# A change to a kernel

A Trainium2 kernel in raw Bass. Each change is traced through the code before it is run; then its result is given, and at the end why.

## The inputs

The reference program's inputs, by name, type and shape:

~~~text
x: float32 [16, 64, 256]
ctx_1024: float32 [16, 1601, 256]
L0_xattn_Wq: float32 [256, 256]
L0_xattn_bq: float32 [256]
L0_xattn_Wk: float32 [256, 256]
L0_xattn_bk: float32 [256]
L0_xattn_Wv: float32 [256, 256]
L0_xattn_bv: float32 [256]
L0_xattn_Wo: float32 [256, 256]
L0_xattn_bo: float32 [256]
L0_attn_weight_q: float32 [256, 256]
L0_attn_weight_k: float32 [256, 256]
L0_attn_weight_v: float32 [256, 256]
L0_attn_theta: float32 [256]
L0_ffn_in_proj_w: float32 [768, 256]
L0_ffn_in_proj_b: float32 [768]
L0_ffn_out_proj_w: float32 [256, 256]
L0_ffn_out_proj_b: float32 [256]
L0_ffn_ln1_g: float32 [256]
L0_ffn_ln1_b: float32 [256]
L0_ffn_ln2_g: float32 [256]
L0_ffn_ln2_b: float32 [256]
L0_ffn_wg: float32 [256, 8]
L0_ffn_w1: float32 [8, 256, 1024]
L0_ffn_b1: float32 [8, 1024]
L0_ffn_w2: float32 [8, 1024, 256]
L0_ffn_b2: float32 [8, 256]
L1_xattn_norm_w: float32 [256]
L1_xattn_norm_b: float32 [256]
L1_xattn_norm1_w: float32 [256]
L1_xattn_norm1_b: float32 [256]
L1_xattn_Wq: float32 [256, 256]
L1_xattn_bq: float32 [256]
L1_xattn_Wk: float32 [256, 256]
L1_xattn_bk: float32 [256]
L1_xattn_Wv: float32 [256, 256]
L1_xattn_bv: float32 [256]
L1_xattn_Wo: float32 [256, 256]
L1_xattn_bo: float32 [256]
L1_attn_input_weights: float32 [256, 256]
L1_attn_xis: float32 [256]
L1_attn_proj_matrix: float32 [256, 256]
L1_ffn_q_node_w: float32 [15, 256]
L1_ffn_q_node_b: float32 [15]
L1_ffn_q_w1: float32 [16, 256, 64]
L1_ffn_q_b1: float32 [16, 64]
L1_ffn_q_w2: float32 [16, 64, 256]
L1_ffn_q_b2: float32 [16, 256]
L1_ffn_k_node_w: float32 [15, 256]
L1_ffn_k_node_b: float32 [15]
L1_ffn_k_w1: float32 [16, 256, 64]
L1_ffn_k_b1: float32 [16, 64]
L1_ffn_k_w2: float32 [16, 64, 256]
L1_ffn_k_b2: float32 [16, 256]
L1_ffn_v_node_w: float32 [15, 256]
L1_ffn_v_node_b: float32 [15]
L1_ffn_v_w1: float32 [16, 256, 64]
L1_ffn_v_b1: float32 [16, 64]
L1_ffn_v_w2: float32 [16, 64, 256]
L1_ffn_v_b2: float32 [16, 256]
~~~

## The kernel

This version passes the check below. Parts that the changes do not touch are left out, as marked.

~~~python
from contextlib import ExitStack
import concourse.bass as bass
import numpy as np
# ... lines 4 to 9 stand in the diff
B, L, D = 16, 64, 256
S = 1601
P = 128
N = B * L
NT = N // P
KD = D // P
NC = -(-S // P)
SL = S - (NC - 1) * P
SW = -(-S // 4)
QUARTERS = [(i * SW, min(SW, S - i * SW)) for i in range(4)]
# ... lines 20 to 26 left out
H1, HD1 = 16, 16
NLEAF, NNODE, DEPTH, TREES = 16, 15, 4, 3
HALF = N // 2
# ... lines 30 to 58 left out
class Core:
    def __init__(self, nc, ctx):
        self.nc, self.sig = nc, None
        self.psum = ctx.enter_context(nc.psum_tensor("psum", [P, 8, 512], F32))
        self.params, self.packs = {}, {}
    def tensor(self, ctx, name, shape, dt=F32):
        return ctx.enter_context(self.nc.sbuf_tensor(name, shape, dt))
    def phase(self, build, *args):
        self.sig = Signals(self.nc)
        build(self, *args)
        self.sig.close()
    def load_pack(self, ctx, pack):
        tile = self.tensor(ctx, pack, [P, WIDTH[pack]])
        self.packs[pack] = tile
        at = 0
# ... lines 74 to 77 left out
    def p(self, name):
        return self.params[name]
    def w(self, name):
        return self.params[name].rearrange("p (k n) -> p k n", k=KD)
def natural(dram):
    return dram.rearrange("(t b) l d -> (b l) t d", t=NT)
def norm_vector(dve, sig, tag, scratch, src, dst, ready=(), gain=None, shift=None):
    stats, moments, var, std, rstd = scratch
    for s, v in ready:
        dve.wait_ge(s, v)
    for t in range(NT):
        dve.bn_stats(stats[:, t, :], src[:, t, :]).then_inc(sig(f"{tag}_stats"), 1)
    for t in range(NT):
        dve.wait_ge(sig(f"{tag}_stats"), t + 1)
        dve.bn_aggr(moments[:, t, :], stats[:, t, :]).then_inc(sig(f"{tag}_moments"), 1)
    dve.wait_ge(sig(f"{tag}_moments"), NT)
    dve.tensor_scalar(var[:, :], moments[:, :, 1], EPS, None, ALU.add).then_inc(sig(f"{tag}_var"), 1)
    dve.wait_ge(sig(f"{tag}_std"), 1)
    dve.reciprocal(rstd[:, :], std[:, :]).then_inc(sig(f"{tag}_rstd"), 1)
    dve.wait_ge(sig(f"{tag}_rstd"), 1)
    for t in range(NT):
        dve.tensor_scalar(dst[:, t, :], src[:, t, :], moments[:, t, 0:1], rstd[:, t:t + 1],
                          ALU.subtract, ALU.mult).then_inc(sig(f"{tag}_out"), 1)
    if gain is not None:
        dve.wait_ge(sig(f"{tag}_out"), NT)
        for t in range(NT):
            dve.tensor_tensor(dst[:, t, :], dst[:, t, :], gain, ALU.mult).then_inc(sig(f"{tag}_gained"), 1)
        for t in range(NT):
            dve.wait_ge(sig(f"{tag}_gained"), t + 1)
            dve.tensor_tensor(dst[:, t, :], dst[:, t, :], shift, ALU.add).then_inc(sig(f"{tag}_shifted"), 1)
# ... lines 108 to 110 left out
def turn_tensor(pe, core, tag, src, first, ready, free=()):
    for s, v in free:
        pe.wait_ge(s, v)
    for c in range(2):
        for s, each in ready:
            pe.wait_ge(s, 4 * (c + 1) if each else 1)
        for k in range(KD):
            for j in range(4):
                last = pe.transpose(core.psum[:, first + 2 * c + k, j * P:(j + 1) * P],
                                    src[:, 4 * c + j, k * P:(k + 1) * P], core.p("ident"))
            last.then_inc(core.sig(f"{tag}_ps"), 1)
# ... lines 122 to 125 left out
def turn_scalar(act, core, tag, dst, first, group=False):
    for c in range(2):
        act.wait_ge(core.sig(f"{tag}_ps"), 2 * c + 1)
        out, bank = dst[:, 0, c * HALF:(c + 1) * HALF], core.psum[:, first + 2 * c, :]
        if group:
            out, bank = by_group(dst, 0, c), grouped(bank)
        act.activation(out, bank, ACT.Copy).then_inc(core.sig(f"{tag}_a"), 1)
def turn_vector(dve, core, tag, dst, first, group=False):
    for c in range(2):
        dve.wait_ge(core.sig(f"{tag}_ps"), 2 * c + 2)
        out, bank = dst[:, 1, c * HALF:(c + 1) * HALF], core.psum[:, first + 2 * c + 1, :]
        if group:
            out, bank = by_group(dst, 1, c), grouped(bank)
        dve.tensor_copy(out, bank).then_inc(core.sig(f"{tag}_d"), 1)
def project_tensor(pe, core, tag, weight, src, first, src_tag, free=(), ready=()):
# ... lines 141 to 150 left out
def project_scalar(act, core, tag, dst, first, bias=None, scale=1.0):
    for c in range(2):
        act.wait_ge(core.sig(f"{tag}_ps"), 2 * c + 1)
        b = 0.0 if bias is None else bias[:, 0:1]
        act.activation(dst[:, 0, c * HALF:(c + 1) * HALF], core.psum[:, first + 2 * c, :],
                       ACT.Identity, bias=b, scale=scale).then_inc(core.sig(f"{tag}_a"), 1)
def project_vector(dve, core, tag, dst, first, bias, op=ALU.add):
    for c in range(2):
        dve.wait_ge(core.sig(f"{tag}_ps"), 2 * c + 2)
        dve.tensor_scalar(dst[:, 1, c * HALF:(c + 1) * HALF], core.psum[:, first + 2 * c + 1, :],
                          bias[:, 1:2], None, op).then_inc(core.sig(f"{tag}_d"), 1)
def both(sig, tag, v=2):
    return [(sig(f"{tag}_a"), v), (sig(f"{tag}_d"), v)]
def rows_tensor(pe, core, tag, src, weight, first, waits):
# ... lines 165 to 179 left out
def phase_topk_read(core, x, drams, cstats):
    nc, sig, ps = core.nc, core.sig, core.psum
    with ExitStack() as ctx:
# ... lines 183 to 200 left out
        fence = core.tensor(ctx, "a_fence", [P, 1])
# ... lines 202 to 205 left out
        T_BANK, V_BANK = 4, 6
        @block.sync
        def _(sp):
            sp.dma_start(x[:, :, :], natural(drams["x"])).then_inc(sig("a_x_in"), 16)
            sp.dma_start(core.packs["pk"][:, :], drams["pk"]).then_inc(sig("ident_in"), 16)
            sp.dma_start(params[:, :], drams["pa"]).then_inc(sig("a_params_in"), 16)
            def load(i, u, turn):
                for j in range(2):
                    at = bass.ds(4 * i + 2 * u + j, 1)
                    if turn is not None:
                        sp.wait_ge(sig("a_scores_ps"), 8 * i + 4 * u - 4)
                    sp.dma_start(cT[:, u, j, :, :], ctxT[at].rearrange("b (k p) s -> p (b k) s", p=P))\
                      .then_inc(sig(f"a_cT_in{u}{j}"), 16)
                for j in range(2):
                    at = bass.ds(4 * i + 2 * u + j, 1)
                    if turn is not None:
                        sp.wait_ge(sig("a_pair_read"), 2 * i + u - 1)
                        sp.wait_ge(sig("a_pair_stats"), 2 * i + u - 1)
# ... lines 224 to 299 left out
        def _(act):
# ... lines 301 to 306 left out
            def gather(i, u, first=False):
# ... lines 308 to 311 left out
                for c, (s0, w) in enumerate(QUARTERS):
                    act.wait_ge(sig("a_scores_ps"), 4 * n + c + 1)
                    act.activation(scores[:, u, s0:s0 + w], ps[:, c, 0:w], ACT.Identity,
                                   bias=pair_c[:, u:u + 1], scale=D ** -0.5).then_inc(sig("a_scores"), 1)
# ... lines 316 to 323 left out
            def take(i, u, first=False):
# ... lines 325 to 337 left out
                act.activation(read[:, bass.ds(2 * i + u, 1), :].rearrange("p a d -> p (a d)"),
                               ps[:, V_BANK, 0:D], ACT.Copy, scale=inv[:, u:u + 1]).then_inc(sig("a_read"), 1)
# ... lines 340 to 355 left out
        def _(dve):
# ... lines 357 to 367 left out
            def pair_inputs(i, u):
                t = 2 * i + u
                dve.tensor_copy(pair_c[:, u:u + 1], qbk[:, bass.ds(t, 1)]).then_inc(sig("a_pair_c"), 1)
                dve.wait_ge(sig("a_pair_c"), t + 1)
                dve.tensor_copy(pair_q[:, u, :, :], keyqT[:, :, bass.ds(t * P, P)]).then_inc(sig("a_pair_q"), 1)
            def choose(i, u, first=False):
                n = 2 * i + u
                dve.wait_ge(sig("a_scores"), 4 * n + 4)
                for r in range(TOPK // 8):
                    src = scores[:, u, :] if r == 0 else left[:, :]
# ... lines 378 to 380 left out
                    dve.max(best[:, r, :], src).then_inc(sig("a_best"), 1)
# ... lines 382 to 386 left out
                    dve.match_replace(left[:, :], best[:, r, :], src, LOWEST).then_inc(sig("a_left"), 1)
# ... lines 388 to 425 left out
def phase_retention(core, x, drams):
    nc, sig, ps = core.nc, core.sig, core.psum
    with ExitStack() as ctx:
# ... lines 429 to 439 left out
        def _(sp):
            sp.dma_start(params[:, :], drams["pb0"]).then_inc(sig("b_params_in"), 16)
# ... lines 442 to 464 left out
        def _(act):
# ... lines 466 to 472 left out
            for i in range(NT // 2):
                act.wait_ge(sig("b_v_ps"), i + 1)
                act.activation(v[:, 2 * i:2 * i + 2, :], two(ps[:, 4 + i, :]), ACT.Copy).then_inc(sig("b_v"), 1)
        @block.vector
        def _(dve):
# ... lines 478 to 483 left out
            for i in range(2):
                dve.wait_ge(sig("b_sT_ps"), i + 1)
                dve.tensor_tensor(sT[:, 4 * i:4 * i + 4, :], ps[:, i, :].rearrange("p (t n) -> p t n", t=4), decay,
                                  ALU.mult).then_inc(sig("b_sT"), 1)
# ... lines 488 to 503 left out
def phase_mha(core, x, y1, w1, w2, drams):
    nc, sig, ps = core.nc, core.sig, core.psum
    G, J = 8, 8
    with ExitStack() as ctx:
# ... lines 508 to 520 left out
        probT = core.tensor(ctx, "m_probT", [P, 2, H0, P])
# ... lines 522 to 528 left out
        def _(sp):
            sp.dma_start(params[:, :], drams["pb1"]).then_inc(sig("m_params_in"), 16)
# ... lines 531 to 582 left out
        def _(act):
# ... lines 584 to 592 left out
            for g in range(G):
# ... lines 594 to 596 left out
                act.activation(probT[:, g % 2, :, :], ps[:, 4 + g % 2, :], ACT.Copy).then_inc(sig("m_probT"), 1)
                act.wait_ge(sig("m_oT_ps"), g + 1)
                act.activation(group(oT, g)[:, 0, :, :], ps[:, 6 + g % 2, 0:P].rearrange("p (l j) -> p l j", j=J),
                               ACT.Copy).then_inc(sig("m_oT_a"), 1)
            norm_scalar(act, sig, "m_ln2", scratch2)
        @block.vector
        def _(dve):
# ... lines 604 to 612 left out
            mask = core.p("mha_mask").unsqueeze(1).broadcast_to([P, 2, 2 * P])
            def masked(g):
                u = g % 2
                dve.wait_ge(sig("m_s_ps"), g + 1)
                dve.scalar_tensor_tensor(s[:, u, :, :].rearrange("p (r m) n -> p r (m n)", r=2),
                                         ps[:, 2 * u:2 * u + 2, 0:2 * P],
                                         HD0 ** -0.5, mask, ALU.mult, ALU.add).then_inc(sig("m_s"), 1)
# ... lines 620 to 661 left out
def phase_experts(core, x, y1, w1, w2, drams):
    nc, sig, ps = core.nc, core.sig, core.psum
    with ExitStack() as ctx:
# ... lines 665 to 682 left out
        def _(sp):
            sp.dma_start(params[:, :], drams["pc"]).then_inc(sig("c_params_in"), 16)
            with sp.Fori(1, E // 2) as i:
                for u in range(2):
                    sp.wait_ge(sig("c_y_ps"), 2 * i + u - 1)
# ... lines 688 to 773 left out
        def _(dve):
# ... lines 775 to 790 left out
            dve.tensor_tensor(tmp[:, :, :], logit[:, :, :], wide(col[:, 2, :]), ALU.subtract).then_inc(sig("c_less"), 1)
# ... lines 792 to 814 left out
            def hidden(i, u, first=False):
# ... lines 816 to 818 left out
                for q in range(2):
                    dve.wait_ge(sig("c_hT_ps"), 2 * n + q + 1)
                    bias = b1[:, bass.ds(n, 1), 4 * q:4 * q + 4].rearrange("p a f -> p (a f)")
                    dve.tensor_tensor(hT[:, u, 4 * q:4 * q + 4, :], ps[:, q, :].rearrange("p (f n) -> p f n", f=4),
                                      bias.unsqueeze(2).broadcast_to([P, 4, CAP]), ALU.add).then_inc(sig("c_hT"), 1)
            def output(i, u):
                n = 2 * i + u
                dve.wait_ge(sig("c_y_ps"), n + 1)
                at = bass.ds(n, 1)
                dve.tensor_tensor(y[:, at, :].rearrange("p a d -> p (a d)"), ps[:, 2 + u, 0:D],
                                  b2[:, at, :].rearrange("p a d -> p (a d)"), ALU.add).then_inc(sig("c_y"), 1)
# ... lines 830 to 838 left out
            for t in range(NT):
                dve.wait_ge(sig("c_back_ps"), t // 2 + 1)
                dve.scalar_tensor_tensor(y2[:, t, :], ps[:, 4 + t // 2, (t % 2) * D:(t % 2 + 1) * D], gate[:, t:t + 1],
                                         y1[:, t, :], ALU.mult, ALU.add).then_inc(sig("c_y2"), 1)
            norm_vector(dve, sig, "c_ln", scratch, y2, y2, [(sig("c_y2"), NT)], core.p("ln2_g"), core.p("ln2_b"))
            for t in range(NT):
                dve.wait_ge(sig("c_ln_shifted"), t + 1)
                dve.tensor_tensor(x[:, t, :], x[:, t, :], y2[:, t, :], ALU.add).then_inc(sig("c_x"), 1)
# ... lines 847 to 856 stand in the diff
        mean = core.tensor(ctx, "d_mean", [P, B * NC])
        rstd = core.tensor(ctx, "d_rstd", [P, B * NC])
        diff = core.tensor(ctx, "d_diff", [P, B * NC])
        wk = core.tensor(ctx, "d_wk", [P, KD, D])
        wv = core.tensor(ctx, "d_wv", [P, KD, D])
# ... lines 862 to 874 stand in the diff
        negmax = core.tensor(ctx, "d_negmax", [P, 2])
        sums = core.tensor(ctx, "d_sums", [P, 2, 4, 4])
        total = core.tensor(ctx, "d_total", [P, 4])
        inv = core.tensor(ctx, "d_inv", [P, 4])
        invw = core.tensor(ctx, "d_invw", [P, P])
# ... lines 880 to 889 stand in the diff
        outT = OT
        block = ctx.enter_context(nc.Block())
        def mixed_pair(f):
            return mixed[:, :, 2 * f:2 * f + 2, :].rearrange("p h r d -> p r h d")
        def bank_pair(f):
            return ps[0:B * QL, f, :].rearrange("p (r h d) -> p r h d", r=2, h=H1)
# ... lines 896 to 903 left out
        def wait(eng, name, value):
            if not (isinstance(value, int) and value <= 0):
                eng.wait_ge(sig(name), value)
        @block.sync
        def _(sp):
            sp.dma_start(params[:, :], drams["pd"]).then_inc(sig("d_params_in"), 16)
            def load(b, u):
                sp.dma_start(rowsN[:, u, :, :], drams["ctx_rows"][bass.ds(b, 1)].rearrange("b (c p) d -> p (b c) d", p=P))\
                  .then_inc(sig(f"d_rows_in{u}"), 16)
            load(0, 0)
            load(1, 1)
# ... lines 915 to 921 stand in the diff
            for q in range(QL):
                sp.dma_start(drams["mixed"].rearrange("b (h q) d -> q b h d", q=QL)[q],
# ... lines 924 to 937 stand in the diff
                last.then_inc(sig("d_moments"), 1)
                pool.wait_ge(sig("d_moments"), b + 1)
                pool.tensor_tensor(fence[:, 1:2], mean[:, 0:1], mean[:, 0:1], ALU.add)
                for c in range(NC):
                    pool.tensor_scalar(rowsN[:, u, c, :], rowsN[:, u, c, :], moments[:, u, 0, c:c + 1],
                                       moments[:, u, 1, c:c + 1], ALU.subtract, ALU.mult).then_inc(sig("d_normed"), 1)
            def spread_queries(i, u, first=False):
# ... lines 945 to 962 stand in the diff
                for u in range(2):
                    normalise(i, u)
                    spread_queries(i, u)
        @block.tensor
        def _(pe):
            pe.wait_ge(sig("d_params_in"), 16)
            for w, col in (("l1_wk", 0), ("l1_wv", 2)):
                for m in range(KD):
                    for k in range(KD):
# ... lines 972 to 999 stand in the diff
                                             wv[:, k, :], start=(k == 0), stop=(k == KD - 1))
                last.then_inc(sig("d_fill_ps"), 1)
# ... lines 1002 to 1030 stand in the diff
                    for g in range(4):
                        f = m * P + 32 * g
                        last = pe.matmul(ps[32 * g:32 * g + 32, V_BANK, m * P:(m + 1) * P], val[0:w, u, c, f:f + 32],
                                         probT[0:w, g, c, :], start=(c == 0), stop=(c == NC - 1),
                                         tile_position=(0, 32 * g))
                last.then_inc(sig("d_weigh_ps"), 1)
                wait(pe, "d_invw", quad + 1)
                pe.matmul(ps[:, V_BANK, 2 * P + m * P:3 * P + m * P], invw[:, :], core.p("ident"), start=True,
                          stop=True).then_inc(sig("d_invT_ps"), 1)
            def batch(i, u, fills=True):
                nxt = (i, 1) if u == 0 else (i + 1, 0)
                for p in range(PAIRS):
                    if p + 1 < PAIRS:
                        score(i, u, p + 1)
                    elif fills:
                        score(*nxt, 0)
                    these = list(SLOT_FILLS[p]) if fills else []
                    for t in range(4):
                        turn(i, u, p, t)
# ... lines 1050 to 1056 stand in the diff
                fill(0, 0, n)
            turn_tensor(pe, core, "d_natT", nat, 0, [(sig("d_ln1_shifted"), True)])
            project_tensor(pe, core, "d_QT", core.w("l1_wq"), natT, 0, "d_natT", ready=both(sig, "d_natT"))
            for s, n in both(sig, "d_QT"):
                pe.wait_ge(s, n)
            score(0, 0, 0)
            batches(pe, batch, lambda: batch(B // 2 - 1, 1, fills=False))
            pe.wait_ge(sig("d_out"), 2)
            for r in range(HD1):
                for m in range(KD):
                    last = pe.transpose(ps[0:B * QL, r // 2, (r % 2) * D + m * P:(r % 2) * D + (m + 1) * P],
# ... lines 1068 to 1074 stand in the diff
            act.wait_ge(sig("d_rowvar"), 1)
            act.activation(diff[:, :], rstd[:, :], ACT.Sqrt).then_inc(sig("d_rowstd"), 1)
            norm_scalar(act, sig, "d_ln0", scratch)
# ... lines 1078 to 1103 stand in the diff
                act.activation(exps[:, p % 2, s0:s0 + w], ps[:, c, 0:w], ACT.Exp, bias=negmax[:, p % 2:p % 2 + 1],
                               accum_out=sums[:, p // 4, p % 4, c:c + 1]).then_inc(sig("d_exps"), 1)
            def batch(i, u, fills=True):
                nxt = (i, 1) if u == 0 else (i + 1, 0)
                for p in range(PAIRS):
                    these = list(SLOT_FILLS[p]) if fills else []
                    for t in range(4):
                        if p + 1 < PAIRS:
                            exp(i, u, p + 1, t)
                        elif fills:
                            exp(*nxt, 0, t)
# ... lines 1115 to 1121 stand in the diff
            project_scalar(act, core, "d_QT", QT, 0, core.p("l1_bq"))
            for c in range(4):
                exp(0, 0, 0, c)
            batches(act, batch, lambda: batch(B // 2 - 1, 1, fills=False))
            for f in range(0, HD1 // 2, 2):
                act.wait_ge(sig("d_mixed_ps"), f + 1)
                act.activation(mixed_pair(f), bank_pair(f), ACT.Copy).then_inc(sig("d_mixed_a"), 1)
# ... lines 1129 to 1131 left out
        def _(dve):
# ... lines 1133 to 1149 left out
            for dst, w in ((wk, "l1_wk"), (wv, "l1_wv")):
                for k in range(KD):
                    dve.tensor_scalar(dst[:, k, :], core.w(w)[:, k, :], core.p("n_wcol")[:, k:k + 1], None, ALU.mult)\
                       .then_inc(sig("d_weights"), 1)
            dve.wait_ge(sig("d_shift_ps"), 1)
            dve.tensor_tensor(bk[:, :], ps[:, V_BANK, 0:2], core.p("l1_bk"), ALU.add).then_inc(sig("d_shift"), 1)
            dve.tensor_tensor(bv[:, :], ps[:, V_BANK, 2:4], core.p("l1_bv"), ALU.add).then_inc(sig("d_shift"), 1)
# ... lines 1157 to 1167 stand in the diff
                wait(dve, "d_exps", 4 * (n - 1))
                dve.tensor_reduce(negmax[:, p % 2:p % 2 + 1], top[:, p % 2, :], X, ALU.max, negate=True)\
                   .then_inc(sig("d_negmax"), 1)
            def take_turn(i, u, p, t):
                n = PAIRS * (2 * i + u) + p
                if t == 0 and p % 4 == 0:
                    wait(dve, "d_weigh_ps", 2 * (2 * i + u) + p // 4)
                wait(dve, "d_probT_ps", 4 * n + t + 1)
# ... lines 1176 to 1184 stand in the diff
                dve.tensor_reduce(total[:, :], sums[:, m, :, :], X, ALU.add).then_inc(sig("d_total"), 1)
                wait(dve, "d_total", quad + 1)
                dve.reciprocal(inv[:, :], total[:, :]).then_inc(sig("d_inv"), 1)
                wait(dve, "d_inv", quad + 1)
                dve.tensor_copy(invw[:, :].rearrange("p (g n) -> p g n", g=4),
                                inv[:, :].unsqueeze(2).broadcast_to([P, 4, 32])).then_inc(sig("d_invw"), 1)
            def take_heads(i, u, m):
                b = 2 * i + u
                quad = 2 * b + m
                wait(dve, "d_invT_ps", quad + 1)
                dve.tensor_copy(invT[:, :], ps[:, V_BANK, 2 * P + m * P:3 * P + m * P]).then_inc(sig("d_invT"), 1)
                wait(dve, "d_invT", quad + 1)
                dve.tensor_tensor(on[:, :], ps[:, V_BANK, m * P:(m + 1) * P], invT[:, :], ALU.mult)\
                   .then_inc(sig("d_weighed"), 1)
                wait(dve, "d_weighed", quad + 1)
                dve.tensor_scalar(even[:, :], on[:, 0:L], core.p("parity")[:, 0:1], None, ALU.mult)\
                   .then_inc(sig("d_even"), 1)
                wait(dve, "d_even", quad + 1)
                dve.scalar_tensor_tensor(OT[:, m, bass.ds(b * L, L)], on[:, L:2 * L], core.p("parity")[:, 1:2],
                                         even[:, :], ALU.mult, ALU.add).then_inc(sig("d_OT"), 1)
            def batch(i, u, fills=True):
                nxt = (i, 1) if u == 0 else (i + 1, 0)
                for p in range(PAIRS):
                    if p + 1 < PAIRS:
                        top_of(i, u, p + 1)
                    elif fills:
                        top_of(*nxt, 0)
                    if p % 4 == 3:
# ... lines 1213 to 1220 stand in the diff
            for m in range(KD):
                dve.scalar_tensor_tensor(OT[:, m, :], OT[:, m, :], bv[:, m:m + 1], QT[:, m, :], ALU.add, ALU.add)\
                   .then_inc(sig("d_out"), 1)
# ... lines 1224 to 1230 stand in the diff
            for i in range(NT // 2):
                dve.wait_ge(sig("d_proj_ps"), i + 1)
                dve.wait_ge(sig("d_res"), 2 * i + 2)
                dve.tensor_tensor(res[:, 2 * i:2 * i + 2, :], two(ps[:, i, :]), res[:, 2 * i:2 * i + 2, :], ALU.add)\
                   .then_inc(sig("d_sum"), 1)
                dve.wait_ge(sig("d_sum"), i + 1)
                dve.tensor_tensor(x[:, 2 * i:2 * i + 2, :], x[:, 2 * i:2 * i + 2, :], res[:, 2 * i:2 * i + 2, :], ALU.add)\
                   .then_inc(sig("d_x"), 1)
def phase_features(core, x, drams):
    nc, sig, ps = core.nc, core.sig, core.psum
    with ExitStack() as ctx:
# ... lines 1242 to 1248 left out
        half = core.tensor(ctx, "e_half", [P, D])
# ... lines 1250 to 1254 left out
        def _(sp):
            sp.dma_start(params[:, :], drams["pe"]).then_inc(sig("e_params_in"), 16)
# ... lines 1257 to 1264 left out
        def _(pe):
# ... lines 1266 to 1272 left out
            for c in range(2):
# ... lines 1274 to 1276 left out
                cols = slice(c * HALF, (c + 1) * HALF)
                for m in range(KD):
                    exponent(pe, 4 + 2 * c + m, m, xnT[:, :, cols], sqT[:, :, cols], HALF).then_inc(sig("e_exp_ps"), 1)
# ... lines 1280 to 1295 left out
        def _(dve):
            dve.wait_ge(sig("e_params_in"), 16)
            ab = core.p("rf_ab")
            dve.tensor_tensor(half[:, :], ab, ab, ALU.mult).then_inc(sig("e_absq"), 1)
            dve.wait_ge(sig("e_absq"), 1)
            dve.tensor_scalar(half[:, :], half[:, :], -0.5, None, ALU.mult).then_inc(sig("e_half"), 1)
            for k in range(KD):
                dve.tensor_tensor(gw[:, k, :], core.w("rf_gsT")[:, k, :], ab, ALU.mult).then_inc(sig("e_gw"), 1)
            dve.tensor_tensor(wsqT[:, :, :], core.w("rf_iwT"), core.w("rf_iwT"), ALU.mult).then_inc(sig("e_wsqT"), 1)
            norm_vector(dve, sig, "e_ln", scratch, x, xn)
            dve.wait_ge(sig("e_amp"), 1)
            dve.tensor_scalar(amp[:, 1, :], amp[:, 0, :], 256.0 ** -0.5, None, ALU.mult).then_inc(sig("e_amp2"), 1)
# ... lines 1308 to 1313 left out
            for c in range(2):
                for s, n in both(sig, "e_xnT", c + 1):
                    dve.wait_ge(s, n)
                cols = slice(c * HALF, (c + 1) * HALF)
                dve.tensor_tensor(sqT[:, :, cols], xnT[:, :, cols], xnT[:, :, cols], ALU.mult).then_inc(sig("e_sqT"), 1)
            for i in range(4):
                cols = slice((i // 2) * HALF, (i // 2 + 1) * HALF)
                dve.wait_ge(sig("e_feats_raw"), i + 1)
                dve.tensor_scalar(feats[:, i % 2, cols], feats[:, i % 2, cols], amp[:, 1, i % 2:i % 2 + 1], None,
                                  ALU.mult).then_inc(sig("e_feats"), 1)
# ... lines 1324 to 1327 left out
def phase_trees(core, x, drams):
    nc, sig, ps = core.nc, core.sig, core.psum
    HC = 8
    with ExitStack() as ctx:
# ... lines 1332 to 1342 left out
        own = core.tensor(ctx, "f_own", [P, 2, HALF])
# ... lines 1344 to 1348 left out
        probT = core.tensor(ctx, "f_probT", [P, NT, P])
# ... lines 1350 to 1360 left out
        def _(sp):
            sp.dma_start(params[:, :], drams["pf"]).then_inc(sig("f_params_in"), 16)
        @block.tensor
        def _(pe):
# ... lines 1365 to 1387 left out
            def first(n):
                j, c, h = work[n]
                cols = slice(c * HALF, (c + 1) * HALF)
# ... lines 1391 to 1399 left out
            def second(n):
                j, c, h = work[n]
                cols = slice(c * HALF, (c + 1) * HALF)
# ... lines 1403 to 1444 left out
        def _(act):
# ... lines 1446 to 1450 left out
            for j in range(TREES):
                for c in range(2):
                    cols = slice(c * HALF, (c + 1) * HALF)
                    act.wait_ge(sig("f_leafT"), 2 * j + c + 1)
                    act.activation(leafB[:, j, cols], leafT[:, j, cols], ACT.Copy).then_inc(sig("f_leafB"), 1)
# ... lines 1456 to 1466 left out
            for i in range(NT // 2):
                act.wait_ge(sig("f_val_ps"), i + 1)
                act.activation(val[:, 2 * i:2 * i + 2, :], two(ps[:, i, :]), ACT.Copy).then_inc(sig("f_val"), 1)
# ... lines 1470 to 1472 left out
            for i in range(2):
                act.wait_ge(sig("f_probT_ps"), i + 1)
                act.activation(probT[:, 4 * i:4 * i + 4, :], ps[:, 6 + i, :], ACT.Copy).then_inc(sig("f_probT"), 1)
        @block.vector
        def _(dve):
# ... lines 1478 to 1517 left out
            mask = core.p("pair_mask").unsqueeze(1).broadcast_to([P, 4, P])
            for i in range(2):
                bank = ps[:, 4 + i, :].rearrange("p (t n) -> p t n", t=4)
# ... lines 1521 to 1546 left out
        core = Core(nc, ctx)
# ... lines 1548 to 1562 left out
def store(core, x, out):
    sig = core.sig
    with ExitStack() as ctx:
        block = ctx.enter_context(core.nc.Block())
        @block.sync
        def _(sp):
            sp.dma_start(out, x[:, :, :]).then_inc(sig("x_out"), 16)
            sp.wait_ge(sig("x_out"), 16)
# ... lines 1571 to 1576 left out
def lay_out(a):
# ... lines 1578 to 1614 left out
    v["n1_w"], v["n1_b"] = rows(a["L1_xattn_norm1_w"]), rows(a["L1_xattn_norm1_b"])
    for n in "qkvo":
        v[f"l1_w{n}"] = halves(a[f"L1_xattn_W{n}"])
# ... lines 1618 to 1624 stand in the diff
    v["rf_ab"], v["rf_abcol"] = rows(a["L1_attn_xis"]), column(a["L1_attn_xis"])
    trees = "qkv"
    v["ff_nodes"] = halves(np.concatenate([a[f"L1_ffn_{n}_node_w"] for n in trees]).T)
    v["ff_nodeb"] = rows(np.concatenate([a[f"L1_ffn_{n}_node_b"] for n in trees]))
    v["ff_w1"] = np.concatenate([halves(a[f"L1_ffn_{n}_w1"].transpose(1, 0, 2).reshape(D, -1)) for n in trees], 1)
    v["ff_w2"] = np.concatenate([a[f"L1_ffn_{n}_w2"].reshape(8, P, D).transpose(1, 0, 2).reshape(P, -1)
# ... lines 1631 to 1640 left out
    for pack, parts in PACKS.items():
        for name, n in parts:
            assert v[name].shape == (P, n), (name, v[name].shape)
        packed[pack] = np.ascontiguousarray(np.concatenate([v[name] for name, _ in parts], 1))
    ctx = a["ctx_1024"]
    padded = np.zeros((B, NC * P, D), ctx.dtype)
    padded[:, 0:S] = ctx
    packed["ctx_rows"] = padded
    packed["ctxT"] = np.ascontiguousarray(ctx.transpose(0, 2, 1))
    packed["x"] = a["x"]
    packed["moe_w1"] = a["L0_ffn_w1"]
    packed["moe_w2"] = a["L0_ffn_w2"]
    return packed
STOP = 6
def kernel(**inputs):
    import concourse.bacc as _bacc
    from concourse.bass_utils import run_bass_kernel_spmd as _run
    nc = _bacc.Bacc("TRN2", target_bir_lowering=False, num_devices=1)
    arrays = lay_out({k: np.asarray(v) for k, v in inputs.items()})
    drams = {}
    for name, a in arrays.items():
        arrays[name] = np.ascontiguousarray(a)
        drams[name] = nc.dram_tensor(name + "_dram", a.shape, mybir.dt.from_np(a.dtype), kind="ExternalInput").ap()
    out = nc.dram_tensor("out_dram", (B, L, D), F32, kind="ExternalOutput").ap()
    drams["mixed"] = nc.dram_tensor("mixed_dram", (B, L, D), F32, kind="Internal").ap()
# ... lines 1666 to 1668 left out
~~~

## The check

Each version is built for the chip and then run in the instruction-level simulator with its race detector on. The run must end, and the outputs must be finite and agree with the reference within bounds. A version can fail by a data race, a semaphore race, a deadlock, NaN or inf, wrong values, a read of memory that it has not written, or a refusal by the build. The simulator fills memory that was never written with NaN and refuses most reads of bytes that still belong to an earlier tile.

## Change 1, to the kernel above

~~~diff
--- before.py
+++ after.py
@@ -4,6 +4,7 @@
 from concourse import mybir
 F32 = mybir.dt.float32
 BF16 = mybir.dt.bfloat16
+F32R = mybir.dt.float32r
 ALU = mybir.AluOpType
 ACT = mybir.ActivationFunctionType
 X = mybir.AxisListType.X
@@ -847,10 +848,21 @@
 def phase_heads_read(core, x, drams, cstats):
     nc, sig, ps = core.nc, core.sig, core.psum
     PAIRS = H1 // 2
-    FILLS = 8 + 8 + 7
-    SLOT_FILLS = [range(0, 4), range(4, 8), range(8, 12), range(12, 16),
-                  range(16, 18), range(18, 20), range(20, 22), range(22, 23)]
-    T_BANK, F_BANK, V_BANK = 4, 5, 7
+    SE = S + S % 2
+    EVEN_QUARTERS = [(0, 402), (402, 400), (802, 400), (1202, 400)]
+    ORDER = [("r", g, k) for g in range(4) for k in range(KD)] + [("v", 0, 0), ("v", 1, 0)]
+    ORDER += [("k", 0, q) for q in range(4)] + [("v", c, 0) for c in range(2, 7)] + [("k", 1, q) for q in range(4)]
+    FILLS = len(ORDER)
+    SLOT_FILLS = [range(0, 4), range(4, 8), range(8, 10), range(10, 14),
+                  range(14, 16), range(16, 18), range(18, 19), range(19, 23)]
+    ROWS_END, KEYS0_END, KEYS1, VALUES_END = 8, 14, 19, 19
+    T_BANK, V_BANK = 4, 7
+    def fill_bank(n):
+        return 7 - (n if n < KEYS1 else n - KEYS1) % 2
+    def fill_before(b, n):
+        if n < 2:
+            return b - 1, n + 21
+        return b, {KEYS1: 18, KEYS1 + 1: 17}.get(n, n - 2)
     with ExitStack() as ctx:
         params = core.load_pack(ctx, "pd")
         scratch, scratch2, scratch3 = (scratch_of(core, ctx, f"d_ln{i}") for i in range(3))
@@ -862,13 +874,16 @@
         bk = core.tensor(ctx, "d_bk", [P, KD])
         bv = core.tensor(ctx, "d_bv", [P, KD])
         rowsN = core.tensor(ctx, "d_rowsN", [P, 2, NC, D])
-        rowsT = core.tensor(ctx, "d_rowsT", [P, KD, S])
-        keyT = core.tensor(ctx, "d_keyT", [P, 2, KD, S])
+        rowsT = core.tensor(ctx, "d_rowsT", [P, KD, SE])
+        keys = core.tensor(ctx, "d_keys", [P, KD, 2, SE], F32R)
         val = core.tensor(ctx, "d_val", [P, 2, NC, D])
         moments = core.tensor(ctx, "d_rowmoments", [P, 2, 2, NC])
         QT = core.tensor(ctx, "d_QT", [P, KD, N])
         OT = core.tensor(ctx, "d_OT", [P, KD, N])
-        pairq = core.tensor(ctx, "d_pairq", [P, 2, KD, 4, 2, L])
+        pairq = core.tensor(ctx, "d_pairq", [P, 2, 2, KD, 4, 2, L], F32R)
+        tileq = core.tensor(ctx, "d_tileq", [P, 2, KD, L])
+        tileqH = core.tensor(ctx, "d_tileqH", [P, 2, 2, KD, L], F32R)
+        tileqL = core.tensor(ctx, "d_tileqL", [P, 2, 2, KD, L], F32R)
         exps = core.tensor(ctx, "d_exps", [P, 2, S])
         probT = core.tensor(ctx, "d_probT", [P, 4, NC, P])
         top = core.tensor(ctx, "d_top", [P, 2, 4])
@@ -880,10 +895,13 @@
         invT = core.tensor(ctx, "d_invT", [P, P])
         on = core.tensor(ctx, "d_on", [P, P])
         even = core.tensor(ctx, "d_even", [P, L])
-        fence = core.tensor(ctx, "d_fence", [P, 3])
-        nat = core.tensor(ctx, "d_nat", [P, NT, D])
-        res = core.tensor(ctx, "d_res", [P, NT, D])
-        natT = res[:, :, :].rearrange("p t d -> p (t d)").rearrange("p (k n) -> p k n", k=KD)
+        fence = core.tensor(ctx, "d_fence", [P, 4])
+        early = probT[:, :, :, :].rearrange("p g c n -> p (g c n)")
+        nat = early[:, 0:NT * D].rearrange("p (t d) -> p t d", t=NT)
+        natT = early[:, NT * D:2 * NT * D].rearrange("p (k n) -> p k n", k=KD)
+        late = rowsN[:, :, :, :].rearrange("p u c d -> p (u c d)")
+        nat2 = late[:, 0:NT * D].rearrange("p (t d) -> p t d", t=NT)
+        res = late[:, NT * D:2 * NT * D].rearrange("p (t d) -> p t d", t=NT)
         QL = L // HD1
         mixed = probT[:, :, :, :].rearrange("p g c n -> p (g c n)")[0:B * QL, 0:H1 * D]\
             .rearrange("p (h r d) -> p h r d", h=H1, r=HD1)
@@ -915,7 +933,7 @@
             with sp.Fori(1, B // 2) as i:
                 for u in range(2):
                     b = 2 * i + u
-                    sp.wait_ge(sig("d_fill_ps"), FILLS * (b - 2) + 8)
+                    sp.wait_ge(sig("d_fill_ps"), FILLS * (b - 2) + ROWS_END)
                     load(b, u)
             sp.wait_ge(sig("d_mixed_a"), 4)
             sp.wait_ge(sig("d_mixed_d"), 4)
@@ -924,14 +942,14 @@
                              mixed[q:B * QL:QL, :, :, :].rearrange("p h r d -> p h (r d)"))\
                   .then_inc(sig("d_mixed_out"), 16)
             sp.wait_ge(sig("d_mixed_out"), 16 * QL)
-            sp.dma_start(res[:, :, :], natural(drams["mixed"])).then_inc(sig("d_nat"), 16)
+            sp.dma_start(res, natural(drams["mixed"])).then_inc(sig("d_nat"), 16)
         @block.gpsimd
         def _(pool):
             def normalise(i, u, first=False):
                 b = 2 * i + u
                 pool.wait_ge(sig(f"d_rows_in{u}"), 16 * i + 16)
                 if not first:
-                    pool.wait_ge(sig("d_fill_ps"), FILLS * (b - 2) + 8)
+                    pool.wait_ge(sig("d_fill_ps"), FILLS * (b - 2) + ROWS_END)
                 pool.tensor_tensor(fence[:, 0:1], mean[:, 0:1], mean[:, 0:1], ALU.add)
                 for n, src in enumerate((mean, rstd)):
                     last = pool.tensor_copy(moments[:, u, n, :], src[:, bass.ds(b * NC, NC)])
@@ -945,18 +963,21 @@
                 b = 2 * i + u
                 if not first:
                     pool.wait_ge(sig("d_s_ps"), 4 * PAIRS * (b - 1))
-                    pool.tensor_tensor(fence[:, 2:3], mean[:, 0:1], mean[:, 0:1], ALU.add)
-                out = pairq[:, u, :, :, :, :].rearrange("p m g r q -> p (g r) m q")
-                q = QT[:, :, bass.ds(b * L, L)].unsqueeze(1).broadcast_to([P, 8, KD, L])
-                mask = core.p("head_mask").unsqueeze(2).unsqueeze(3).broadcast_to([P, 8, KD, L])
-                for m in range(KD):
-                    last = pool.tensor_tensor(out[:, :, m, :], q[:, :, m, :], mask[:, :, m, :], ALU.mult)
+                wait(pool, "d_pairq", b)
+                pool.wait_ge(sig("d_tileq"), b + 1)
+                pool.tensor_tensor(fence[:, 2:3], mean[:, 0:1], mean[:, 0:1], ALU.add)
+                mask = core.p("head_mask").rearrange("p (a c) -> p a c", a=2)
+                for part, q in enumerate((tileqH, tileqL)):
+                    out = pairq[:, u, part, :, :, :, :].rearrange("p m g r q -> p m (g r) q")
+                    for m in range(KD):
+                        for a in range(2):
+                            last = pool.tensor_tensor(out[:, m, 4 * a:4 * a + 4, :],
+                                                      q[:, u, a, m, :].bitcast(F32).unsqueeze(1).broadcast_to([P, 4, L]),
+                                                      mask[:, a, :].unsqueeze(2).broadcast_to([P, 4, L]), ALU.mult)
                 last.then_inc(sig("d_pairq"), 1)
             pool.wait_ge(sig("d_rstd"), 1)
             normalise(0, 0, first=True)
             normalise(0, 1, first=True)
-            for s, n in both(sig, "d_QT"):
-                pool.wait_ge(s, n)
             spread_queries(0, 0, first=True)
             spread_queries(0, 1, first=True)
             with pool.Fori(1, B // 2) as i:
@@ -972,28 +993,38 @@
                         last = pe.matmul(ps[:, V_BANK, col + m:col + m + 1], core.w(w)[:, k, m * P:(m + 1) * P],
                                          core.p("n_bcol")[:, k:k + 1], start=(k == 0), stop=(k == KD - 1))
             last.then_inc(sig("d_shift_ps"), 1)
+            def taken(b, n):
+                wait(pe, "d_fill", FILLS * b + n + 1)
+                kind, m, q = ORDER[n]
+                if kind == "k":
+                    wait(pe, "d_lows", 8 * b + 4 * m + q + 1)
             def fill(i, u, n):
                 b = 2 * i + u
-                at = FILLS * b + n
-                bank = F_BANK + (u + n) % 2
-                wait(pe, "d_fill", at - 1)
-                if n < 8:
-                    g, k = n // 2, n % 2
-                    for c in range(4 * g, min(4 * g + 4, NC)):
-                        w = P if c < NC - 1 else SL
-                        if k == 0:
+                bank = fill_bank(n)
+                kind, j, q = ORDER[n]
+                taken(*fill_before(b, n))
+                if n == 0:
+                    wait(pe, "d_weighed", 2 * (b - 1))
+                elif n == KEYS0_END:
+                    wait(pe, "d_weighed", 2 * (b - 1) + 1)
+                if kind == "r":
+                    for c in range(4 * j, min(4 * j + 4, NC)):
+                        w = P if c < NC - 1 else SL + S % 2
+                        if q == 0:
                             wait(pe, "d_normed", NC * b + c + 1)
                         last = pe.transpose(ps[:, bank, (c % 4) * P:(c % 4) * P + w],
-                                            rowsN[0:w, u, c, k * P:(k + 1) * P], core.p("ident")[0:w, 0:w])
-                elif n < 16:
-                    m, (s0, w) = (n - 8) // 4, QUARTERS[(n - 8) % 4]
-                    if n == 8:
-                        wait(pe, "d_fill", FILLS * b + 8)
+                                            rowsN[0:w, u, c, q * P:(q + 1) * P], core.p("ident")[0:w, 0:w])
+                elif kind == "k":
+                    s0, w = EVEN_QUARTERS[q]
+                    if n == KEYS0_END - 4:
+                        wait(pe, "d_fill", FILLS * b + ROWS_END)
                     for k in range(KD):
-                        last = pe.matmul(ps[:, bank, 0:w], wk[:, k, m * P:(m + 1) * P], rowsT[:, k, s0:s0 + w],
+                        last = pe.matmul(ps[:, bank, 0:w], wk[:, k, j * P:(j + 1) * P], rowsT[:, k, s0:s0 + w],
                                          start=(k == 0), stop=(k == KD - 1))
                 else:
-                    for c in range(2 * (n - 16), min(2 * (n - 16) + 2, NC)):
+                    if j == 0:
+                        wait(pe, "d_fill", FILLS * b + ROWS_END)
+                    for c in range(2 * j, min(2 * j + 2, NC)):
                         w = P if c < NC - 1 else SL
                         for k in range(KD):
                             last = pe.matmul(ps[0:w, bank, (c % 2) * D:(c % 2 + 1) * D], rowsT[:, k, c * P:c * P + w],
@@ -1002,29 +1033,33 @@
             def score(i, u, p):
                 b = 2 * i + u
                 n = PAIRS * b + p
+                m, g = p // 4, p % 4
                 if p == 0:
                     wait(pe, "d_pairq", b + 1)
-                    wait(pe, "d_fill", FILLS * b + 16)
-                for c, (s0, w) in enumerate(QUARTERS):
+                if g == 0:
+                    wait(pe, "d_lows", 8 * b + 4 * m + 4)
+                for c, (s0, w) in enumerate(EVEN_QUARTERS):
                     wait(pe, "d_exps", 4 * n + c - 3)
-                    last = pe.matmul(ps[:, c, 0:w], pairq[:, u, p // 4, p % 4, :, :], keyT[:, u, p // 4, s0:s0 + w],
-                                     start=True, stop=True)
+                    for part in range(2):
+                        last = pe.matmul(ps[:, c, 0:w], pairq[:, u, part, m, g, :, :], keys[:, m, g // 2, s0:s0 + w],
+                                         start=(part == 0), stop=(part == 1))
                     last.then_inc(sig("d_s_ps"), 1)
             def turn(i, u, p, t):
                 n = PAIRS * (2 * i + u) + p
                 if t == 0:
                     wait(pe, "d_exps", 4 * n + 4)
-                wait(pe, "d_probT", 4 * n + t)
+                wait(pe, "d_probT", 4 * n + t - 1)
                 for c in range(4 * t, min(4 * t + 4, NC)):
                     w = P if c < NC - 1 else SL
-                    last = pe.transpose(ps[0:w, T_BANK, (c % 4) * P:(c % 4 + 1) * P],
+                    last = pe.transpose(ps[0:w, T_BANK + t % 2, (c % 4) * P:(c % 4 + 1) * P],
                                         exps[:, p % 2, c * P:c * P + w], core.p("ident"))
                 last.then_inc(sig("d_probT_ps"), 1)
-            def weigh(i, u, m):
+            def weigh(i, u, m, fills):
                 b = 2 * i + u
                 quad = 2 * b + m
                 wait(pe, "d_probT", 4 * PAIRS * b + 16 * m + 16)
-                wait(pe, "d_fill", FILLS * b + FILLS)
+                wait(pe, "d_fill", FILLS * b + VALUES_END)
+                taken(*((b + 1, (KEYS0_END - 2, FILLS - 2)[m]) if fills else (b, FILLS - 2)))
                 wait(pe, "d_weighed", quad)
                 for c in range(NC):
                     w = P if c < NC - 1 else SL
@@ -1050,7 +1085,7 @@
                         if t < len(these):
                             fill(*nxt, these[t])
                     if p % 4 == 3:
-                        weigh(i, u, p // 4)
+                        weigh(i, u, p // 4, fills)
             pe.wait_ge(sig("d_weights"), 4)
             pe.wait_ge(sig("d_shift"), 2)
             for n in range(FILLS):
@@ -1068,7 +1103,7 @@
                                         OT[:, m, r:N:HD1], core.p("ident"))
                 if r % 2:
                     last.then_inc(sig("d_mixed_ps"), 1)
-            turn_tensor(pe, core, "d_outT", nat, 4, [(sig("d_ln2_shifted"), True)])
+            turn_tensor(pe, core, "d_outT", nat2, 4, [(sig("d_ln2_shifted"), True)])
             rows_tensor(pe, core, "d_proj", outT, core.w("l1_wo"), 0, both(sig, "d_outT"))
         @block.scalar
         def _(act):
@@ -1078,26 +1113,30 @@
             norm_scalar(act, sig, "d_ln1", scratch2)
             def take_fill(i, u, n):
                 b = 2 * i + u
-                bank = F_BANK + (u + n) % 2
+                bank = fill_bank(n)
+                kind, j, q = ORDER[n]
                 wait(act, "d_fill_ps", FILLS * b + n + 1)
-                if n < 8:
-                    g, k = n // 2, n % 2
-                    w = min(4 * P, S - 4 * P * g)
-                    act.activation(rowsT[:, k, 4 * P * g:4 * P * g + w], ps[:, bank, 0:w], ACT.Copy)\
+                if kind == "r":
+                    w = min(4 * P, SE - 4 * P * j)
+                    act.activation(rowsT[:, q, 4 * P * j:4 * P * j + w], ps[:, bank, 0:w], ACT.Copy)\
                        .then_inc(sig("d_fill"), 1)
-                elif n < 16:
-                    m, (s0, w) = (n - 8) // 4, QUARTERS[(n - 8) % 4]
-                    act.activation(keyT[:, u, m, s0:s0 + w], ps[:, bank, 0:w], ACT.Identity, bias=bk[:, m:m + 1])\
-                       .then_inc(sig("d_fill"), 1)
+                elif kind == "k":
+                    s0, w = EVEN_QUARTERS[q]
+                    for half in range(2):
+                        r = slice(64 * half, 64 * half + 64)
+                        last = act.activation(keys[r, j, half, s0:s0 + w], ps[r, bank, 0:w], ACT.Identity,
+                                              bias=bk[r, j:j + 1])
+                    last.then_inc(sig("d_fill"), 1)
                 else:
-                    c = 2 * (n - 16)
+                    c = 2 * j
                     if c + 1 < NC:
                         act.activation(val[:, u, c:c + 2, :], two(ps[:, bank, :]), ACT.Copy).then_inc(sig("d_fill"), 1)
                     else:
                         act.activation(val[0:SL, u, c, :], ps[0:SL, bank, 0:D], ACT.Copy).then_inc(sig("d_fill"), 1)
             def exp(i, u, p, c):
                 n = PAIRS * (2 * i + u) + p
-                s0, w = QUARTERS[c]
+                s0, w = EVEN_QUARTERS[c]
+                w = min(w, S - s0)
                 if c == 0:
                     wait(act, "d_negmax", n + 1)
                     wait(act, "d_probT_ps", 4 * (n - 1))
@@ -1115,7 +1154,7 @@
                         if t < len(these):
                             take_fill(*nxt, these[t])
             for n in range(FILLS):
-                if n == 8:
+                if n == ROWS_END:
                     act.wait_ge(sig("d_shift"), 2)
                 take_fill(0, 0, n)
             turn_scalar(act, core, "d_natT", natT, 0)
@@ -1157,11 +1196,10 @@
             norm_vector(dve, sig, "d_ln0", scratch, x, nat)
             norm_vector(dve, sig, "d_ln1", scratch2, nat, nat, [(sig("d_ln0_out"), NT)], core.p("n_wrow"),
                         core.p("n_brow"))
-            turn_vector(dve, core, "d_natT", natT, 0)
-            project_vector(dve, core, "d_QT", QT, 0, core.p("l1_bq"))
             def top_of(i, u, p):
                 n = PAIRS * (2 * i + u) + p
-                for c, (s0, w) in enumerate(QUARTERS):
+                for c, (s0, w) in enumerate(EVEN_QUARTERS):
+                    w = min(w, S - s0)
                     wait(dve, "d_s_ps", 4 * n + c + 1)
                     dve.tensor_reduce(top[:, p % 2, c:c + 1], ps[:, c, 0:w], X, ALU.max).then_inc(sig("d_top"), 1)
                 wait(dve, "d_top", 4 * n + 4)
@@ -1176,9 +1214,34 @@
                 g = p % 4
                 if t < 3:
                     dve.tensor_copy(probT[:, g, 4 * t:4 * t + 4, :],
-                                    ps[:, T_BANK, :].rearrange("p (c n) -> p c n", c=4)).then_inc(sig("d_probT"), 1)
+                                    ps[:, T_BANK + t % 2, :].rearrange("p (c n) -> p c n", c=4)).then_inc(sig("d_probT"), 1)
                 else:
-                    dve.tensor_copy(probT[0:SL, g, NC - 1, :], ps[0:SL, T_BANK, 0:P]).then_inc(sig("d_probT"), 1)
+                    dve.tensor_copy(probT[0:SL, g, NC - 1, :], ps[0:SL, T_BANK + 1, 0:P]).then_inc(sig("d_probT"), 1)
+            def take_lows(i, u, m, q):
+                b = 2 * i + u
+                n = ORDER.index(("k", m, q))
+                bank = fill_bank(n)
+                s0, w = EVEN_QUARTERS[q]
+                wait(dve, "d_fill", FILLS * b + n + 1)
+                for half in range(2):
+                    r, o = slice(64 * half, 64 * half + 64), slice(64 - 64 * half, 128 - 64 * half)
+                    last = dve.scalar_tensor_tensor(keys[o, m, half, s0:s0 + w], ps[r, bank, 0:w], bk[r, m:m + 1],
+                                                    keys[r, m, half, s0:s0 + w].bitcast(F32), ALU.add, ALU.subtract)
+                last.then_inc(sig("d_lows"), 1)
+            def tile_queries(i, u):
+                b = 2 * i + u
+                wait(dve, "d_pairq", b - 1)
+                wait(dve, "d_tileq", b)
+                cols = bass.ds(b * L, L)
+                for a in range(2):
+                    src = slice(64 * a, 64 * a + 64)
+                    for o in (slice(0, 64), slice(64, 128)):
+                        dve.tensor_copy(tileq[o, a, :, :], QT[src, :, cols]).then_inc(sig("d_tileq_whole"), 1)
+                wait(dve, "d_tileq_whole", 4 * b + 4)
+                dve.tensor_copy(tileqH[:, u, :, :, :], tileq[:, :, :, :]).then_inc(sig("d_tileqH"), 1)
+                wait(dve, "d_tileqH", b + 1)
+                dve.tensor_tensor(tileqL[:, u, :, :, :], tileq[:, :, :, :], tileqH[:, u, :, :, :].bitcast(F32),
+                                  ALU.subtract).then_inc(sig("d_tileq"), 1)
             def inverses(i, u, m):
                 quad = 2 * (2 * i + u) + m
                 wait(dve, "d_exps", 4 * PAIRS * (2 * i + u) + 16 * m + 16)
@@ -1213,8 +1276,21 @@
                         inverses(i, u, p // 4)
                     for t in range(4):
                         take_turn(i, u, p, t)
+                        if p % 4 == 3 and fills:
+                            take_lows(*nxt, p // 4, t)
                     if p % 4 == 3:
                         take_heads(i, u, p // 4)
+                    if p == 4 and not (isinstance(i, int) and i + 1 == B // 2):
+                        tile_queries(i + 1, u)
+            for m in range(KD):
+                for q in range(4):
+                    take_lows(0, 0, m, q)
+            turn_vector(dve, core, "d_natT", natT, 0)
+            project_vector(dve, core, "d_QT", QT, 0, core.p("l1_bq"))
+            for s, n in both(sig, "d_QT"):
+                dve.wait_ge(s, n)
+            tile_queries(0, 0)
+            tile_queries(0, 1)
             top_of(0, 0, 0)
             batches(dve, batch, lambda: batch(B // 2 - 1, 1, fills=False))
             dve.wait_ge(sig("d_OT"), 2 * B)
@@ -1224,7 +1300,7 @@
             for f in range(1, HD1 // 2, 2):
                 dve.wait_ge(sig("d_mixed_ps"), f + 1)
                 dve.tensor_copy(mixed_pair(f), bank_pair(f)).then_inc(sig("d_mixed_d"), 1)
-            norm_vector(dve, sig, "d_ln2", scratch3, res, nat, [(sig("d_nat"), 16)], core.p("n1_w"), core.p("n1_b"))
+            norm_vector(dve, sig, "d_ln2", scratch3, res, nat2, [(sig("d_nat"), 16)], core.p("n1_w"), core.p("n1_b"))
             turn_vector(dve, core, "d_outT", outT, 4)
             for t in range(NT):
                 dve.tensor_tensor(res[:, t, :], res[:, t, :], core.p("l1_bo"), ALU.add).then_inc(sig("d_res"), 1)
@@ -1618,7 +1694,8 @@
     for n in ("bq", "bk", "bv"):
         v[f"l1_{n}"] = column(a[f"L1_xattn_{n}"])
     v["l1_bo"] = rows(a["L1_xattn_bo"])
-    v["head_mask"] = np.where(p[:, None] // HD1 == np.arange(8)[None, :], HD1 ** -0.5, 0).astype(np.float32)
+    own = (p[:, None] // HD1 == np.arange(8)[None, :]) | ((p[:, None] + 64) % P // HD1 == np.arange(8)[None, :])
+    v["head_mask"] = np.where(own, HD1 ** -0.5, 0).astype(np.float32)
     v["parity"] = (p[:, None] // HD1 % 2 == np.arange(2)[None, :]).astype(np.float32)
     v["rf_gsT"] = halves(a["L1_attn_proj_matrix"].T)
     v["rf_iwT"] = halves(a["L1_attn_input_weights"].T)
~~~

### Trace

1. The hunks, in order.
- Header: adds `F32R`.
- Constants: `SE` = 1602, `EVEN_QUARTERS`, `ORDER`, new `SLOT_FILLS`, `fill_bank` on banks 6 and 7, `fill_before`.
- Tensors: `rowsT` widened; `keys`, `pairq`, `tileqH`, `tileqL` in F32R; `tileq`; `nat`, `natT` alias `probT`; `nat2`, `res` alias `rowsN`.
- Sync: same value 8 under a name; DMA into aliased `res`.
- Pool: `spread_queries` reads `tileqH`/`tileqL`, waits `d_pairq`, `d_tileq`; the `d_QT` waits go.
- PE: `taken`, new `fill`, two matmuls per score quarter, `turn` on banks 4 and 5, new waits in `weigh`, `nat2`.
- ACT: `take_fill` writes `keys` by halves; `exp` clips the width.
- DVE: `take_lows`, `tile_queries`, `turn_vector` and `project_vector` moved later.
- Host: `head_mask` doubled over both partition halves.

2. Counts. `ORDER` has 8 + 2 + 4 + 5 + 4 = 23 entries: r 0–7, v 8–9, k0 10–13, v 14–18, k1 19–22. Slots 3 and 7 hold 10–13 and 19–22. `d_lows` gains 8 per batch. The quarters end at 1602, each at most 402 wide, inside a 512 bank.

3. Fill banks. Even n below 19 gives bank 7, odd gives 6; n = 19, 20, 21, 22 give 7, 6, 7, 6. Previous user of the bank: n = 0 follows (b−1, 21), n = 1 follows (b−1, 22), 19 follows 18, 20 follows 17, otherwise n−2. `fill_before` returns exactly these, and `taken` adds `d_lows` for k entries. At b = 0 the values are −1 and 0, skipped by `wait`.

4. Bank 7 is also `V_BANK`. In batch b, `weigh(m=0)` follows fills (b+1, 10–13) and waits `taken(b+1, 12)`, the last bank-7 fill. The next bank-7 write is fill 14, which waits `d_weighed` ≥ 2(b+1−1)+1 = 2b+1, the count after `take_heads` m = 0 reads the bank. `weigh(m=1)` waits `taken(b+1, 21)`; fill 0 of b+2 waits `d_weighed` ≥ 2b+2. In the last batch `taken(15, 21)` covers the final fills. DVE `take_lows` reads the bank after `d_fill`, so ACT and DVE do not overlap on it.

5. Is `keys`, now single-buffered, overwritten under a score? ACT writes `keys[:, 0]` of b+1 in slot 3 after `d_fill_ps`. The last m = 0 score of batch b, p = 3, was issued in slot 2, before those fills. The Trainium skill, "PSUM — Partial Sum Buffer", states that matmuls start and complete in program order, and the fill's increment sits on a matmul. For m = 1, score 7 is issued in slot 6, fills 19–22 in slot 7. Readers wait `d_lows` ≥ 8b+4m+4: score (b, 4) needs 8b+8, given in slot 7 of batch b−1; score (b+1, 0) needs 8b+12, given in slot 3 of b. ACT writes partitions r of `half`, DVE the partitions o, so all 128 are written before that count.

6. Cycles. Slot 3, t = 2: PE fill 12 waits lows q = 0 of fill 10. DVE runs `take_turn` t = 0 then `take_lows` q = 0, needing ACT's take of fill 10. ACT first runs `exp(4, 0)`, needing `d_negmax` from `top_of(4)`, which DVE ran at the slot's head after score 4. No loop. Prologue: PE fill 12 of b = 0 needs DVE's lows, which sit after two `norm_vector` calls served by ACT's `norm_scalar` before its fills. Pool `spread_queries(b)` needs `d_tileq` ≥ b+1, made at p = 4 of batch b−2, which needs `d_pairq` ≥ b−1, already required by score (b−2, 0). Tiles 2–15 come from i = 0..6; how `batches` passes i = 7 is left out.

7. `turn` on two banks. Turn index k = 4n+t uses bank 4 + t%2, last used by k−2, freed at count k−1: `4 * n + t - 1` matches. DVE t = 3 reads `T_BANK + 1` = 5, where PE wrote.

8. Aliases. `probT` holds 4·13·128 = 6656 floats per partition; `nat` and `natT` take 4096. First `probT` write follows turn (0,0,0), behind exp, score and `both(sig, "d_QT")`, after all reads of `natT`. `rowsN` also holds 6656. The DMA into `res` follows `d_mixed_out`, behind `d_out` and every fill. `nat2` is written after `d_nat`. Both close through semaphores.

9. Extra column. Chunk 12 has SL = 65, transposed at w = 66; `padded` rows are zero and normalised by Pool over all partitions. The statistics for row 1601 come from lines left out. Column 1601 reaches only score column 1601, cut by `min(w, S - s0)` = 399 in `exp` and `top_of`.

10. Values. `keys[:, m, h]` holds the high part of dims 64h..64h+63 on one half and the low part on the other. `tileq[o, a]` copies the same dims onto both halves. The mask column j is live at partitions 16(j%4).. on both halves; g//2 = a matches `keys[:, m, g // 2]`. The two parts sum to (qH+qL)(kH+kL). `d_tileq_whole` reaches 4b+4 only after all four copies; `wait(dve, "d_tileq", b)` frees `tileq`. `tileqH[u]` is freed by `d_pairq` ≥ b−1, `pairq[u]` by `d_s_ps` ≥ 32(b−1).

11. Operand legality in `take_lows`. The SBUF inputs `bk[r]` and `keys[r]` share a start partition; the Trainium skill, "VectorE: DVE Perf Modes", gives refusal NCC_IBIR297 only when those differ. One tensor input is PSUM. The output starts on the other half. On that shift, and on F32R outputs from ACT, DVE and Pool, the Trainium skill does not say. These stay open risks of refusal.

12. Space, floats per partition. `pairq` 2048 → 4096; `tileq` 256, `tileqH` and `tileqL` 512 each; `keys` 6408 against 6404; `nat` and `res` drop 4096. Net −759 floats, a shrink.

13. Removed Pool waits on `d_QT`. Pool no longer reads `QT`; DVE waits `both(sig, "d_QT")` before `tile_queries`. Pool's own rewrite is preceded by `wait(pool, "d_pairq", b)`.

14. Prologue on bank 7. DVE reads `ps[:, V_BANK, 0:4]` for `bk`, `bv`; `pe.wait_ge(sig("d_shift"), 2)` stands before the first fill. ACT waits `d_shift` at n = 8, before k fills at 10. DVE reads `bk` after `d_fill`, which follows that wait. Fill 8 waits `d_fill` ≥ 23b+8 for `rowsT`; r fills of b+1 follow all PE readers of `rowsT` in b. Those r fills are transposes, which the tensor path runs as matmuls.

15. Weighing. No printed line shows a certain race, cycle or wrong index. The open risks, in order met: a build refusal on F32R operands or the partition-shifted DVE output, then an ordering the detector does not grant on `keys` or `val`. The riskiest new access is the overwrite of single-buffered `keys` and the shared bank 7, closed by `wait(act, "d_fill_ps", FILLS * b + n + 1)` and the `taken` call in `weigh`. The version is expected to pass, with moderate confidence.

Verdict before the run: it passes the check (chance of passing: 58 in 100).

### Result

The version passed the check.

## Why change 1 passed

A near version failed with a data race:

~~~text
RaceCondition: Single-core race (core 0)
WRITE(d_tileq) without proper synchronization with prior op READ(d_tileq) which is DVE instruction #828, but this WRITE is only synchronized with DVE instructions through #827.
Prior Instruction I-7941 : DVE TensorTensor wait:S[d_tileqH]>=1 out=[dt.float32r@d_tileqL_set:[[512, 128], [1, 256]]] in=[dt.float32@d_tileq_set:[[256, 128], [1, 256]], dt.float32@d_tileqH_set:[[512, 128], [1, 256]]] op=AluOpType.subtract  update:S[d_tileq]++1
Current Instruction I-7942 : DVE TensorCopy out=[dt.float32@d_tileq_set:[[256, 64], [1, 128]]] in=[dt.float32@d_QT_set+64:[[2048, 64], [1024, 2], [1, 64]]]  update:S[d_tileq_whole]++1
~~~

From that version to this one:

~~~diff
--- before.py
+++ after.py
@@ -964,7 +964,7 @@
                 if not first:
                     pool.wait_ge(sig("d_s_ps"), 4 * PAIRS * (b - 1))
-                    pool.tensor_tensor(fence[:, 2:3], mean[:, 0:1], mean[:, 0:1], ALU.add)
+                wait(pool, "d_pairq", b)
                 pool.wait_ge(sig("d_tileq"), b + 1)
-                pool.tensor_tensor(fence[:, 3:4], mean[:, 0:1], mean[:, 0:1], ALU.add)
+                pool.tensor_tensor(fence[:, 2:3], mean[:, 0:1], mean[:, 0:1], ALU.add)
                 mask = core.p("head_mask").rearrange("p (a c) -> p a c", a=2)
                 for part, q in enumerate((tileqH, tileqL)):
@@ -1232,4 +1232,5 @@
                 b = 2 * i + u
                 wait(dve, "d_pairq", b - 1)
+                wait(dve, "d_tileq", b)
                 cols = bass.ds(b * L, L)
                 for a in range(2):
@@ -1728,5 +1729,5 @@
     packed["moe_w2"] = a["L0_ffn_w2"]
     return packed
-STOP = 4
+STOP = 6
 def kernel(**inputs):
     import concourse.bacc as _bacc
~~~

The most fragile place is the new tensor `tileq`. It has one buffer, shape `[P, 2, KD, L]`, with no `u` index. Each call of `tile_queries` fills it with four `dve.tensor_copy` instructions, and its last reader is the subtract into `tileqL`, which increments `d_tileq`. The prologue calls `tile_queries(0, 0)` and `tile_queries(0, 1)` back to back. For b = 1, `wait(dve, "d_pairq", b - 1)` has value 0 and `wait` skips it.

The line that keeps it right is `wait(dve, "d_tileq", b)`. For b = 1 it requires 1, the increment on the subtract of b = 0.

The near version lacked this line. It also differed in Pool's `d_pairq` wait, its `fence` writes and `STOP`; none of these lines reads or writes `tileq`. Its message names the pair. I-7941 is the subtract reading `d_tileq` under `d_tileqH>=1`, so b = 0. I-7942 is the first copy of b = 1, with no wait.

The rule comes from the message: a VectorE write over bytes that an earlier VectorE instruction reads needs proper synchronization, a wait or an explicit drain, and queue order is not counted as such. The Trainium skill, "VectorE: DVE Perf Modes", measures stale data only for same-engine read-after-write. It does not say whether this write-after-read harms a chip, and that case was not run.

The trace in hindsight. The forecast was right. Step 10 decided it: "`wait(dve, "d_tileq", b)` frees `tileq`", although step 15 ranked `keys` and bank 7 riskier.

Step 12 is false: "Net −759 floats". The terms it lists sum to −764, and it omits `rowsT` growing by 2 and `fence` by 1. The sum 2048 + 256 + 1024 + 4 + 2 + 1 − 4096 gives −761.

Steps 6 and 9 rested on left-out lines: `batches`, and the statistics for row 1601.

The pass settles the build doubts of step 11, since F32R outputs and the shifted output in `take_lows` were accepted. It also settles the detector doubt on `keys` and `val`. It settles nothing about the chip.

To carry over. When a change adds a single-buffered scratch tensor that one engine both reads and rewrites in successive calls, check that the rewrite comes after a wait that covers the last reader or after an explicit drain. Run the first calls by hand, because a wait whose value falls to 0 there is skipped.
